# A change to a kernel

A Trainium2 kernel in raw Bass. Each change is traced through the code before it is run; then its result is given, and at the end why.

## The inputs

From the reference program:

~~~python
kernel_name = 'mk_gnn_resnorm_d2_gnn_r32_086d25'
~~~

The reference program's inputs, by name, type and shape:

~~~text
x: float32 [3125, 256]
src: int32 [53125]
dst: int32 [53125]
edge_attr_32: float32 [53125, 32]
edge_type_3: int32 [53125]
L0_gnn_w1q: float32 [256, 256]
L0_gnn_b1q: float32 [256]
L0_gnn_w1k: float32 [256, 256]
L0_gnn_b1k: float32 [256]
L0_gnn_w1v: float32 [256, 256]
L0_gnn_b1v: float32 [256]
L0_gnn_w1s: float32 [256, 256]
L0_gnn_b1s: float32 [256]
L0_gnn_g1: float32 [256]
L0_gnn_be1: float32 [256]
L0_gnn_w2q: float32 [256, 256]
L0_gnn_b2q: float32 [256]
L0_gnn_w2k: float32 [256, 256]
L0_gnn_b2k: float32 [256]
L0_gnn_w2v: float32 [256, 256]
L0_gnn_b2v: float32 [256]
L0_gnn_w2s: float32 [256, 256]
L0_gnn_b2s: float32 [256]
L0_gnn_g2: float32 [256]
L0_gnn_be2: float32 [256]
L1_gnn_W: float32 [3, 3, 256, 256]
L1_gnn_root: float32 [3, 256, 256]
L1_gnn_bias: float32 [3, 256]
L1_gnn_nn_w: float32 [256, 32]
L1_gnn_nn_b: float32 [256]
~~~

## The kernel

This version passes the check below. Parts that the changes do not touch are left out, as marked.

~~~python
from contextlib import ExitStack
import concourse.bass as bass
from concourse import mybir
ALU = mybir.AluOpType
ACT = mybir.ActivationFunctionType
AX = mybir.AxisListType
F32 = mybir.dt.float32
BF16 = mybir.dt.bfloat16
I32 = mybir.dt.int32
P = 128
N, D = 3125, 256
E = 53125
HEADS, HD = 4, 64
VW = HD + 1
ND = 32
# ... lines 16 to 18 left out
NT = -(-N // P)
WPT = P // W
NWP = NT * WPT
NP = NT * P
NTAIL = N - (NT - 1) * P
T = (E + NW * (P - 1)) // P
U = 8
TU = 2 * U
Q = 4
QUADS = TU // Q
RL = 4
TRIPS = T // TU
# ... lines 31 to 36 left out
REC = 36
C_SRC, C_DL, C_SEG = ND, ND + 1, ND + 2
SEG = NREL * W
# ... lines 40 to 45 stand in the diff
MASKED, RESTART, KEEP = 1e30, 1e29, -1e30
assert EP * EJ == E and T == TRIPS * TU and G == GTRIPS * GU and NWP > NW and T % P == 0
class Count:
    def __init__(self, sem):
        self.sem, self.n = sem, 0
    def inc(self, instruction, by=1):
        instruction.then_inc(self.sem, by)
        self.n += by
        return self.n
def live(trip, u, lag):
    return not isinstance(trip, int) or 0 <= trip * U + u - lag < PAIRS
def run_steps(eng, lag, step):
    for u in range(U):
        step(0, u)
    with eng.Fori(1, TRIPS) as trip:
        for u in range(U):
            step(trip, u)
    for u in range(lag):
        step(TRIPS, u)
# ... lines 65 to 71 left out
def build(nc, a, out):
    ctx = ExitStack()
    with ctx:
        def sb(name, shape, dt):
            return ctx.enter_context(nc.sbuf_tensor(name, shape, dt))
        def sem(name):
            return ctx.enter_context(nc.semaphore(name))
# ... lines 79 to 81 left out
        eat_d = dram("edge_attr_T", (TRIPS, P, QUADS * P))
# ... lines 83 to 85 left out
        ident = sb("ident", [P, P], F32)
        before = sb("before", [EP, EP], BF16)
# ... lines 88 to 101 left out
        wts = sb("wts", [P, 2, 4, 2, D], F32)
# ... lines 103 to 106 left out
        bias_kv = sb("bias_kv", [P, 2, 2, D], F32)
        bias_r = sb("bias_r", [P, 3, D], F32)
        nnw = sb("nnw", [P, 2, ND], F32)
        nnwt = sb("nnwt", [P, D], F32)
        ht_flat = sb("ht", [P, 2 * NP], F32)
        ht = ht_flat[:, :].rearrange("p (c n) -> p c n", c=2)
# ... lines 113 to 115 left out
        st = region[:, 0:2 * NP].rearrange("p (c n) -> p c n", c=2)
        qblk = region[:, 2 * NP:2 * NP + NWP * P].rearrange("p (w c m) -> p w c m", c=2, m=2 * W)
        at = 2 * NP + NWP * P
        acc = region[:, at:at + NWP * VW].rearrange("p (w v) -> p w v", v=VW)
# ... lines 120 to 123 left out
        gring = sb("gring", [P, TU // 2, KVW], F32)
# ... lines 125 to 130 left out
        kvrow = rows[:, :].rearrange("p (s k) -> p s k", s=2)
# ... lines 132 to 142 left out
        meta = sort_space(EJ * (REC - ND)).rearrange("p (j r) -> p j r", r=REC - ND)
        onehot_w = sort_space(GU * CG * NW // 2, BF16).rearrange("p (g c w) -> p g c w", g=GU, c=CG)
        rank = sort_space(CG * NW).rearrange("p (c w) -> p c w", c=CG)
        assert sort_at[0] <= REGION
# ... lines 147 to 156 left out
        blank = gring[:, 0:5, :].rearrange("p u k -> p (u k)")[:, 0:UC * REC].rearrange("p (t r) -> p t r", r=REC)
        iota_t = gring[0:NW, 5, 0:T]
        tile_w = ht[:, 0, 0:T]
# ... lines 160 to 168 stand in the diff
        xs = ht_flat[:, behind:behind + 4 * (P + 1)].rearrange("p (s e) -> p s e", e=P + 1)
        behind += 4 * (P + 1)
        assert behind <= 2 * NP
# ... lines 172 to 189 left out
        ntop = sb("ntop", [P, TU], F32)
# ... lines 191 to 193 left out
        bn_t = sb("bn_t", [P, 2, 4], F32)
# ... lines 195 to 199 left out
        bank = [ctx.enter_context(nc.psum_tensor(f"bank{i}", [P, 512], F32)) for i in range(8)]
        s_edges = sem("s_edges")
        s_small = sem("s_small")
        s_wr = [sem(f"s_wr{l}") for l in range(3)]
        s_pool = sem("s_pool")
        s_vec = sem("s_vec")
# ... lines 206 to 211 left out
        s_sea = [sem(f"s_sea{i}") for i in range(GU)]
        s_scat = [sem(f"s_scat{i}") for i in range(GU)]
        s_chunk = [sem(f"s_chunk{i}") for i in range(2)]
# ... lines 215 to 221 stand in the diff
        s_proj = sem("s_proj")
        s_pev = sem("s_pev")
        s_kvo = [sem(f"s_kvo{i}") for i in range(2)]
        s_idx = sem("s_idx")
        s_g = [sem(f"s_g{i}") for i in range(U)]
        s_gate = sem("s_gate")
        s_gatev = sem("s_gatev")
        s_q = [sem(f"s_q{i}") for i in range(RL)]
# ... lines 230 to 233 left out
        s_tr = sem("s_tr")
        s_add = sem("s_add")
# ... lines 236 to 246 left out
        pool_n, vec_n = Count(s_pool), Count(s_vec)
        events = {}
        def event(name):
            if name not in events:
                events[name] = sem("e_" + name)
            return events[name]
        ROWSTEPS = 8
        NPROJ = [NT + 2 * 2 * NB + NT, 2 * 2 * NB + NT]
# ... lines 255 to 257 left out
        def gpsimd_program(g):
            def step(ins):
                return pool_n.inc(ins)
# ... lines 261 to 289 left out
            g.wait_ge(s_blank, 16 * NUC)
# ... lines 291 to 303 left out
            def gather_layer(seq, rows, slot_rows, used, used_base):
                indices = seq * (1 + TRIPS * QUADS)
                def step(trip, u):
                    quad = u // 2
                    if u % 2 == 0:
# ... lines 309 to 314 stand in the diff
                        g.indirect_dma_start(
                            out=slot_rows(i), out_offset=None, in_=rows,
# ... lines 317 to 330 stand in the diff
            g.wait_ge(s_clr, 2)
            g.memset(eat, 1.0).then_inc(s_clr, 1)
            g.wait_ge(s_clr, 3)
# ... lines 334 to 353 left out
        def sync_program(sp):
# ... lines 355 to 358 left out
            for k in range(NUC):
                sp.dma_start(rec_v[:, k * UC:(k + 1) * UC, :], blank).then_inc(s_blank, 16)
            def weights(slot, k, w, done):
                sp.dma_start(wts[:, slot, k, :, :], w.rearrange("(c p) n -> p c n", p=P)).then_inc(done, 16)
            for l in range(2):
                for k, n in enumerate("qkvs"):
                    weights(l, k, a[f"L0_gnn_w{l + 1}{n}"], s_small)
                for t, n in ((bias_q, "b{}q"), (bias_s, "b{}s"), (gamma, "g{}"), (beta, "be{}")):
                    sp.dma_start(t[:, l, :], a["L0_gnn_" + n.format(l + 1)].rearrange("(c p) -> p c", p=P),
                                 allow_slow_non_contiguous=True).then_inc(s_small, 16)
                for k, n in enumerate("kv"):
                    sp.dma_start(bias_kv[:, l, k, :], a[f"L0_gnn_b{l + 1}{n}"].partition_broadcast(P)).then_inc(s_small, 16)
            for l in range(3):
                sp.dma_start(bias_r[:, l, :], a["L1_gnn_bias"][l, :].partition_broadcast(P)).then_inc(s_small, 16)
            sp.dma_start(nnw[:, :, :], a["L1_gnn_nn_w"].rearrange("(c p) j -> p c j", p=P)).then_inc(s_small, 16)
            sp.dma_start(nnwt[ND:ND + 1, :], a["L1_gnn_nn_b"].rearrange("(o f) -> o f", o=1)).then_inc(s_small, 16)
# ... lines 375 to 379 left out
                n = NTAIL if tail else P
                sp.dma_start(xr[0:n, slot, :], a["x"][i * P:i * P + n, :]).then_inc(s_xr[slot], 16)
            sp.wait_ge(event("cleared"), 1)
# ... lines 383 to 392 stand in the diff
                if l == 0:
                    for slot in range(GU):
                        sp.wait_ge(s_scat[slot], 16 * CG * GTRIPS)
                    for k in range(NUC):
# ... lines 397 to 399 left out
                        sp.dma_start(chunk[:, k % 2, :, :], rec_v[:, k * UC:(k + 1) * UC, :]).then_inc(s_chunk[k % 2], 16)
# ... lines 401 to 403 left out
                sp.wait_ge(s_pev, sum(NPROJ[:l + 1]))
                pair_w = {}
                def step(trip, u):
                    t = trip * TU + 2 * u
                    if u % 2 == 0:
                        b = u // 2 % 2
                        wait_freed(sp, s_mask, (l * TRIPS + trip) * QUADS + u // 2 - 1)
                        sp.dma_start(dlb[:, b, :], dlt_d[bass.ds(t, Q), :].rearrange("t p -> (t p)")
                                     .partition_broadcast(P)).then_inc(s_dlb[b], 16)
                        pair_w.update(windows(mybir.EngineType.SP, trip * U + u))
                    wait_freed(sp, s_sc, l * PAIRS + trip * U + u - RL + 1)
                    for k, w in enumerate(pair_w[u % 2]):
                        sp.dma_start(qs[:, 2 * (u % RL) + k, :, :],
                                     qblk[:, bass.ds(w, 1), :, :].rearrange("p o c m -> p (o c) m")).then_inc(s_q[u % RL], 16)
                run_steps(sp, 0, step)
            for i in range(NT):
                load_rows(i, 1, s_add, 4 * 2 * NT + i - 1 if 2 <= i < NT - 1 else (4 * 2 * NT if i < 2 else None))
# ... lines 421 to 425 left out
            for l in range(3):
                def step(trip, u):
                    if u % 2:
                        return
                    quad = u // 2
                    wait_freed(sp, s_ew, l * PAIRS + trip * U + u - 2)
                    sp.dma_start(eat[0:ND, quad % 2, :, :],
                                 eat_d[bass.ds(trip, 1), :, quad * P:(quad + 1) * P]
# ... lines 434 to 441 stand in the diff
                        sp.wait_ge(s_dv, STEPD * (l * NT + i + 1))
                        sp.dma_start(h_d[l + 1][i * P:(i + 1) * P, :], orow[:, i % 4, :]).then_inc(s_ho[l][i % 4], 16)
                    if l == 0:
# ... lines 445 to 450 left out
        def load_relational(sp, l):
            if l == 0:
                sp.wait_ge(s_proj, sum(NPROJ))
            if l == 2:
                sp.wait_ge(s_dn, NT)
            for r in range(NREL):
                sp.dma_start(wts[:, l % 2, r, :, :], a["L1_gnn_W"][l, r, :, :].rearrange("(c p) n -> p c n", p=P))\
                    .then_inc(s_wr[l], 16)
            sp.dma_start(wts[:, l % 2, NREL, :, :], a["L1_gnn_root"][l, :, :].rearrange("(c p) n -> p c n", p=P))\
# ... lines 460 to 469 stand in the diff
                pe.wait_ge(s_ohw, trip * GU + slot + 1)
                pe.matmul(cnt, ones_b[0:EP, :], onehot_w[:, slot, :, :].rearrange("p c w -> p (c w)"),
                          start=False, stop=False).then_inc(s_cntw, 1)
# ... lines 473 to 480 left out
            pe.transpose(bank[5][0:NW, 0:P], tend[:, :], ident[:, :]).then_inc(event("tend_c"), 1)
# ... lines 482 to 500 left out
            for slot in range(GU):
                ranks(0, slot)
            with pe.Fori(1, GTRIPS) as trip:
# ... lines 504 to 509 stand in the diff
                    pe.wait_ge(s_pev, NPROJ[0])
                    for k in range(NUC):
                        pe.wait_ge(s_attrs, k + 1)
                        for b in range(4):
                            if k:
                                pe.wait_ge(s_eatc, 4 * (k - 1) + b + 1)
                            for q in range(4):
                                t = 16 * b + 4 * q
                                ins = pe.transpose(bank[b][:, q * P:(q + 1) * P],
                                                   attrs[:, k % 2, t * ND:(t + 4) * ND], ident[:, :])
                            ins.then_inc(s_unp, 1)
                    pe.wait_ge(s_unv, 3 * NUC)
                    for q in range(T // P):
                        ins = pe.transpose(bank[4][:, q * P:(q + 1) * P], dl_f[:, q * P:(q + 1) * P], ident[:, :])
                    ins.then_inc(event("dl_t"), 1)
                    pe.wait_ge(s_eatc, 4 * NUC)
                    pe.wait_ge(event("dlt"), 1)
                else:
                    pe.wait_ge(s_pev, sum(NPROJ))
                attention_tiles(pe, l)
                pe.wait_ge(event("divided"), l + 1)
                for j in range(NT):
                    if j >= 2:
                        pe.wait_ge(s_add, 4 * (l * NT + j - 1))
# ... lines 534 to 540 stand in the diff
                    pe.wait_ge(s_add, 4 * 2 * NT + i - 1)
                for c in range(2):
                    ins = pe.transpose(bank[i % 2][:, c * P:(c + 1) * P], ht[:, c, i * P:(i + 1) * P], ident[:, :])
                ins.then_inc(s_tr, 1)
# ... lines 545 to 547 left out
            for l in range(3):
                pe.wait_ge(s_ht, NT * (l + 1))
                if l == 0:
                    pe.wait_ge(event("nnwt"), 1)
# ... lines 552 to 582 left out
        def features(pe, i, rows, n):
            if n >= 2:
                pe.wait_ge(s_ht, n - 1)
            for c in range(2):
                ins = pe.transpose(bank[4 + n % 2][:, c * P:(c + 1) * P], rows[:, c * P:(c + 1) * P], ident[:, :])
            ins.then_inc(s_htp, 1)
        def project(pe, l):
            job = sum(NPROJ[:l])
            def free(job):
                if job >= 4:
                    pe.wait_ge(s_pev, job - 3)
                return bank[job % 4]
            if l == 0:
                for i in range(NT):
                    slot = 2 if i == NT - 1 else i % 2
                    pe.wait_ge(s_xr[slot], 16 * (1 if slot == 2 else i // 2 + 1))
                    b = free(job)
                    for c in range(2):
                        ins = pe.transpose(b[:, c * P:(c + 1) * P], xr[:, slot, c * P:(c + 1) * P], ident[:, :])
# ... lines 602 to 610 stand in the diff
                        n = min(512, NP - nb * 512)
                        b = free(job)
                        for kc in range(2):
                            ins = pe.matmul(b[:, 0:n], wts[:, l, k, kc, c * P:(c + 1) * P],
# ... lines 615 to 627 stand in the diff
                if live(trip, u, LAG_S):
                    p, slot, r = tile_of(trip, u, LAG_S)
                    pe.wait_ge(s_q[slot % RL], 32 * (2 * (l * TRIPS + r) + slot // RL + 1))
                    pe.wait_ge(s_kt, at + p + 1)
                    wait_freed(pe, s_top, 2 * (at + p - 1))
                    for k in range(2):
                        for c in range(2):
                            ins = pe.matmul(bank[2 + slot % 2][c * 2 * W:(c + 1) * 2 * W, k * P:(k + 1) * P],
                                            qs[:, 2 * (slot % RL) + k, c, :], kt[:, slot % 2, k, c * P:(c + 1) * P],
                                            start=True, stop=True)
                    ins.then_inc(s_sc, 1)
                if live(trip, u, 0):
                    p, slot, r = tile_of(trip, u, 0)
                    pe.wait_ge(s_g[slot], 32 * (l * TRIPS + r + 1))
                    wait_freed(pe, s_kt, at + p - 1)
                    for k in range(2):
                        for c in range(2):
                            ins = pe.transpose(bank[slot % 2][:, (2 * k + c) * P:(2 * k + c + 1) * P],
                                               kv_slot(2 * slot + k)[:, c * P:(c + 1) * P], ident[:, :])
                    ins.then_inc(s_ktp, 1)
                if live(trip, u, LAG_WT):
                    p, slot, r = tile_of(trip, u, LAG_WT)
                    pe.wait_ge(s_e, at + p + 1)
                    wait_freed(pe, s_es, at + p - 1)
                    for k in range(2):
                        ins = pe.transpose(bank[4 + slot % 2][:, k * P:(k + 1) * P], et[:, 2 * (slot % RL) + k, 0:P], ident[:, :])
                    ins.then_inc(s_ep, 1)
                if live(trip, u, LAG_O):
                    p, slot, r = tile_of(trip, u, LAG_O)
                    pe.wait_ge(s_es, at + p + 1)
                    wait_freed(pe, s_acc, 2 * (at + p - 1))
                    for k in range(2):
                        for h in range(HEADS):
                            ins = pe.matmul(bank[6 + slot % 2][h * W:(h + 1) * W, k * VW:(k + 1) * VW],
                                            es[:, slot % 2, k, h * W:(h + 1) * W],
                                            kv_slot(2 * slot + k)[:, D + h * VW:D + (h + 1) * VW], start=True, stop=True)
                    ins.then_inc(s_o, 1)
            run_steps(pe, LAG_O, step)
        def relation_tiles(pe, l):
            at = l * PAIRS
            def step(trip, u):
                if live(trip, u, 0):
                    p, slot, r = tile_of(trip, u, 0)
                    b = slot // 2 % 2
                    if slot % 2 == 0:
                        pe.wait_ge(s_eat[b], 16 * (quads_before(l * TRIPS + r, slot) + 1))
                    wait_freed(pe, s_prod, at + p - RL + 1)
                    for k in range(2):
                        ins = pe.matmul(bank[slot % RL][:, k * D:(k + 1) * D], eat[:, b, 2 * (slot % 2) + k, :], nnwt[:, :],
                                        start=True, stop=True)
                    ins.then_inc(s_ew, 1)
                if live(trip, u, LAG_SUM):
                    p, slot, r = tile_of(trip, u, LAG_SUM)
                    if slot % 2 == 0:
                        pe.wait_ge(s_oh, QUADS * (l * TRIPS + r) + slot // 2 + 1)
                    pe.wait_ge(s_msg, at + p + 1)
                    wait_freed(pe, s_racc, 2 * (at + p - RL + 1))
                    b = bank[RL + slot % RL]
                    for k in range(2):
                        one = oh[:, slot // 2 % 2, 2 * (slot % 2) + k, :]
                        if l == 0:
                            pe.matmul(b[0:SEG, 4 * SEG + k:4 * SEG + k + 1], one, ones_f[:, :], start=True, stop=True)
                        for c in range(2):
                            ins = pe.matmul(b[:, (2 * k + c) * SEG:(2 * k + c + 1) * SEG],
                                            msg[:, slot % 2, (2 * k + c) * P:(2 * k + c + 1) * P], one, start=True, stop=True)
                    ins.then_inc(s_sp, 1)
            run_steps(pe, LAG_SUM, step)
        def scalar_program(act):
            ea_v = a["edge_attr_32"].rearrange("(p j) c -> p j c", p=EP)
            def staging(trip, slot):
# ... lines 698 to 700 left out
                act.dma_start(stage[:, slot, :, 0:ND], ea_v[:, bass.ds(g * CG, CG), :]).then_inc(s_sea[slot], 16)
                act.wait_ge(s_row, ROWSTEPS * (g + 1))
                act.copy(stage[:, slot, :, ND:REC], meta[:, bass.ds(g * CG, CG), :]).then_inc(s_stage, 1)
                act.copy(stage_row[:, slot, :], row_e[:, bass.ds(g * CG, CG)]).then_inc(s_stage, 1)
# ... lines 705 to 709 left out
            for b in range(4 * NUC):
                if b % 4 == 0:
                    k = b // 4
                    act.wait_ge(s_chunk[k % 2], 16 * (k // 2 + 1))
                    if k == 0:
                        act.wait_ge(s_pev, NPROJ[0])
# ... lines 716 to 737 stand in the diff
                act.wait_ge(s_htp, n + 1)
                act.copy(ht[:, :, i * P:(i + 1) * P], bank[4 + n % 2][:, 0:2 * P].rearrange("p (c n) -> p c n", c=2))\
                    .then_inc(s_ht, 1)
# ... lines 741 to 754 left out
        def attention_acts(act, l):
            at = l * PAIRS
            def step(trip, u):
                if live(trip, u, 0):
                    p, slot, r = tile_of(trip, u, 0)
                    act.wait_ge(s_ktp, at + p + 1)
                    wait_freed(act, s_sc, at + p - 1)
                    act.copy(kt[:, slot % 2, :, :].rearrange("p k m -> p (k m)"), bank[slot % 2][:, :]).then_inc(s_kt, 1)
                if live(trip, u, LAG_S):
                    p, slot, r = tile_of(trip, u, LAG_S)
                    wait_freed(act, s_acc, 2 * (at + p - RL + 1))
                    for k in range(2):
                        act.wait_ge(s_top, 2 * (at + p) + k + 1)
                        ins = act.activation(et[:, 2 * (slot % RL) + k, :], xs[:, 2 * (slot % 2) + k, :], ACT.Exp,
                                             bias=ntop[:, 2 * slot + k:2 * slot + k + 1], scale=-1.0)
                    ins.then_inc(s_e, 1)
                if live(trip, u, LAG_WT):
                    p, slot, r = tile_of(trip, u, LAG_WT)
                    act.wait_ge(s_ep, at + p + 1)
                    wait_freed(act, s_o, at + p - 1)
                    act.copy(es[:, slot % 2, :, :].rearrange("p k m -> p (k m)"), bank[4 + slot % 2][:, 0:2 * P]).then_inc(s_es, 1)
            run_steps(act, LAG_WT, step)
        def vector_program(v):
            def step(ins):
                return vec_n.inc(ins)
            def after():
                v.wait_ge(s_vec, vec_n.n)
            def tell(name, ins):
                ins.then_inc(event(name), 1)
                told[name] = told.get(name, 0) + 1
                v.wait_ge(event(name), told[name])
# ... lines 786 to 791 left out
            after()
            step(v.tensor_copy(part_dl[:, :], part_m[:, :]))
            step(v.tensor_copy(meta[:, :, 1], int_e[:, :]))
            after()
            step(v.scalar_tensor_tensor(meta[:, :, 2], typ_e[:, :], float(W), meta[:, :, 1], ALU.mult, ALU.add))
# ... lines 797 to 805 stand in the diff
                v.tensor_tensor(onehot_w[:, slot, :, :],
                                win_f[:, bass.ds(g * CG, CG)].unsqueeze(2).to_broadcast([EP, CG, NW]),
                                iota_w[0:EP, :].unsqueeze(1).to_broadcast([EP, CG, NW]), ALU.is_equal).then_inc(s_ohw, 1)
# ... lines 809 to 818 left out
            step(v.tensor_reduce(cnt_w[:, :], bank[6][:, 0:CG * NW].rearrange("p (c w) -> p w c", c=CG), AX.X, ALU.add))
            after()
            step(v.tensor_scalar(tiles_i[:, :], cnt_w[:, :], float(P - 1), None, ALU.add))
            after()
# ... lines 823 to 844 left out
            def rows_of(trip, slot):
# ... lines 846 to 854 left out
                v.tensor_tensor(rank[:, :, :], rank[:, :, :], onehot_w[:, slot, :, :], ALU.mult).then_inc(s_row, 1)
# ... lines 856 to 858 left out
                v.tensor_reduce(pos_f[:, :], rank[:, :, :], AX.X, ALU.add).then_inc(s_row, 1)
# ... lines 860 to 871 left out
                rows_of(0, slot)
            with v.Fori(1, GTRIPS) as trip:
                for slot in range(GU):
# ... lines 875 to 882 stand in the diff
                        for t, c in ((src_i, C_SRC), (dl_f, C_DL), (seg_f, C_SEG)):
                            v.tensor_copy(t[:, k * UC:(k + 1) * UC], chunk[:, k % 2, :, c]).then_inc(s_unv, 1)
                    v.wait_ge(event("dl_t"), 1)
# ... lines 886 to 895 stand in the diff
                after()
                step(v.reciprocal(rden[:, :], rden[:, :]))
                after()
                tell("divided", v.tensor_tensor(acc[:, :, 0:HD], acc[:, :, 0:HD],
                                                rden[:, :].unsqueeze(2).to_broadcast([P, NWP, HD]), ALU.mult))
                for j in range(NT):
                    v.wait_ge(s_tr, l * NT + j + 1)
                    for h in range(HEADS):
                        o = st[h % 2 * HD:(h % 2 + 1) * HD, h // 2, j * P:(j + 1) * P].rearrange("p (w d) -> p w d", d=W)
                        v.tensor_tensor(o, bank[j % 2][0:HD, :].rearrange("p (w h d) -> p w h d", h=HEADS, d=W)[:, :, h, :],
                                        o, ALU.add).then_inc(s_add, 1)
                v.wait_ge(s_add, 4 * (l + 1) * NT)
                for c in range(2):
                    for nb in range(NB):
                        n = min(512, N - nb * 512)
                        step(v.bn_stats(stats[:, c, nb, :], st[:, c, nb * 512:nb * 512 + n]))
                after()
                for c in range(2):
                    step(v.bn_aggr(mv[:, c, :], stats[:, c, :, :].rearrange("p b s -> p (b s)")))
                after()
                tell("var", v.tensor_scalar(bn_t[:, :, 0], mv[:, :, 1], EPS, None, ALU.add))
                v.wait_ge(event("std"), l + 1)
                step(v.reciprocal(bn_t[:, :, 1], bn_t[:, :, 1]))
                after()
                step(v.tensor_tensor(bn_t[:, :, 2], bn_t[:, :, 1], gamma[:, l, :], ALU.mult))
                after()
# ... lines 922 to 930 stand in the diff
                v.wait_ge(s_xr[slot], 16 * (2 if slot == 2 else NT // 2 + i // 2 + 1))
                v.tensor_tensor(x1[:, i, :], bank[i % 2][:, 0:D], xr[:, slot, :], ALU.add).then_inc(s_add, 1)
            v.wait_ge(s_add, 4 * 2 * NT + NT)
            layer_norm(v, step, after, tell, 0)
            v.wait_ge(s_clr, 3)
            for l in range(3):
                related(v, l)
                if l == 0:
                    v.wait_ge(event("cnt"), 1)
                    step(v.tensor_scalar(inv_t[:, :, :].rearrange("p r i -> p (r i)"), bank[7][:, 0:NREL * NT], 1.0, None, ALU.max))
                    after()
                    step(v.reciprocal(inv_t[:, :, :], inv_t[:, :, :]))
                    after()
                for i in range(NT):
# ... lines 945 to 951 left out
                    v.tensor_tensor(o, bank[b][:, 0:D], bias_r[:, l, :], ALU.add).then_inc(s_dv, 1)
                    for r in range(NREL):
                        p = bank[b + (r + 1) // 2][:, (r + 1) % 2 * D:((r + 1) % 2 + 1) * D]
                        v.wait_ge(s_dv, STEPD * n + r + 1)
                        v.scalar_tensor_tensor(o, p, inv_t[:, r, i:i + 1], o, ALU.mult, ALU.add).then_inc(s_dv, 1)
                    if l == 2:
                        v.wait_ge(s_dv, STEPD * (n + 1))
                        step(v.tensor_tensor(x1[:, i, :], x1[:, i, :], o, ALU.add))
            after()
            layer_norm(v, step, after, tell, 1)
        def layer_norm(v, step, after, tell, n):
            for i in range(NT):
                step(v.bn_stats(ln_st[:, i, :], x1[:, i, :]))
            after()
            for i in range(NT):
                step(v.bn_aggr(ln_mv[:, i, :], ln_st[:, i, :]))
            after()
            tell("ln_var", v.tensor_scalar(ln_sd[:, :, 0], ln_mv[:, :, 1], EPS, None, ALU.add))
            v.wait_ge(event("ln_std"), n + 1)
            step(v.reciprocal(ln_sd[:, :, 1], ln_sd[:, :, 1]))
            after()
# ... lines 973 to 979 stand in the diff
                for i in range(NT):
                    v.wait_ge(s_proj, job + 1)
# ... lines 982 to 987 stand in the diff
                    v.wait_ge(s_proj, job + 1)
                    for k in range(2):
                        ins = v.tensor_scalar(qblk[k * HD:(k + 1) * HD, nb * 512 // W:(nb * 512 + n) // W, c, k * W:(k + 1) * W],
                                              bank[job % 4][k * HD:(k + 1) * HD, 0:n].rearrange("p (w d) -> p w d", d=W),
                                              bias_q[k * HD:(k + 1) * HD, l, c:c + 1], -SCALE, ALU.add, ALU.mult)
                        if k == 0:
                            vec_n.inc(ins)
                    ins.then_inc(s_pev, 1)
                    job += 1
            v.wait_ge(s_vec, vec_n.n)
            for c in range(2):
                for nb in range(NB):
                    n = min(512, NP - nb * 512)
                    v.wait_ge(s_proj, job + 1)
# ... lines 1002 to 1018 stand in the diff
            v.tensor_copy(gidx[:, slot // 2, :], src_i[:, bass.ds((r + 1) * TU + slot // 2 * Q, Q)]).then_inc(s_idx, 1)
        def attended(v, l):
            at = l * PAIRS
            pair_w = {}
            def old_top(p, slot, k):
                i = 2 * slot + k
                wait_freed(v, s_top, 2 * (at + p) + k)
                v.tensor_tensor(xs[:, 2 * (slot % 2) + k, P:P + 1], ntop[:, (i - 1) % TU:(i - 1) % TU + 1],
                                restart[:, bass.ds(2 * p + k, 1)], ALU.max).then_inc(s_old, 1)
            def new_top(p, slot, r, k):
                i = 2 * slot + k
                x = xs[:, 2 * (slot % 2) + k, :]
                if k == 0:
                    if slot % 2 == 0:
                        v.wait_ge(s_mask, QUADS * (l * TRIPS + r) + slot // 2 + 1)
# ... lines 1034 to 1036 left out
                v.tensor_tensor_reduce(x[:, 0:P], bank[2 + slot % 2][:, k * P:(k + 1) * P],
                                       mask[:, slot // 2 % 2, 2 * (slot % 2) + k, :],
                                       1.0, x[:, P:P + 1], ALU.add, ALU.min, ntop[:, i:i + 1]).then_inc(s_top, 1)
            def add_sums(p, slot, k):
# ... lines 1041 to 1044 left out
                v.scalar_tensor_tensor(o, o, et[:, 2 * (slot % RL) + k, P:P + 1],
                                       bank[6 + slot % 2][:, k * VW:(k + 1) * VW], ALU.mult, ALU.add).then_inc(s_acc, 1)
            def step(trip, u):
                scored, summed = live(trip, u, LAG_S), live(trip, u, LAG_ACC)
                ps, slot_s, rs = tile_of(trip, u, LAG_S)
                pa, slot_a, ra = tile_of(trip, u, LAG_ACC)
                if summed and slot_a % 2 == 0:
                    pair_w.update(windows(mybir.EngineType.DVE, pa))
                if scored:
                    wait_freed(v, s_e, at + ps - 1)
                    old_top(ps, slot_s, 0)
                if summed:
                    add_sums(pa, slot_a, 0)
                if scored:
                    new_top(ps, slot_s, rs, 0)
                if summed:
                    add_sums(pa, slot_a, 1)
                if scored:
                    old_top(ps, slot_s, 1)
                if summed and slot_a % 2:
                    next_indices(v, slot_a, ra)
                if u % 2 == 0 and live(trip, u, 0):
                    b = u // 2 % 2
                    v.wait_ge(s_dlb[b], 16 * (quads_before(l * TRIPS + trip, u) + 1))
                    v.tensor_scalar(mask[:, b, :, :].rearrange("p t e -> p (t e)"), dlb[:, b, :], part_dl[:, 0:1], MASKED,
                                    ALU.not_equal, ALU.mult).then_inc(s_mask, 1)
                if scored:
                    new_top(ps, slot_s, rs, 1)
            run_steps(v, LAG_ACC, step)
        def related(v, l):
            at = l * PAIRS
            pair_w = {}
            def step(trip, u):
                if u % 2 == 0 and live(trip, u, 0):
                    b = u // 2 % 2
                    wait_freed(v, s_sp, at + trip * U + u - 2)
                    v.tensor_tensor(oh[:, b, :, :],
                                    seg_f[:, bass.ds(trip * TU + 2 * u, Q)].unsqueeze(2).to_broadcast([P, Q, SEG]),
                                    iota_seg[:, :].unsqueeze(1).to_broadcast([P, Q, SEG]), ALU.is_equal).then_inc(s_oh, 1)
                if live(trip, u, 0):
                    p, slot, r = tile_of(trip, u, 0)
                    v.wait_ge(s_g[slot], 32 * ((2 + l) * TRIPS + r + 1))
                    v.wait_ge(s_ew, at + p + 1)
                    wait_freed(v, s_msg, at + p - 1)
                    v.tensor_tensor(prod[:, slot % 2, :], bank[slot % RL][:, :],
                                    gring_r[:, 2 * slot:2 * slot + 2, :].rearrange("p k f -> p (k f)"), ALU.mult).then_inc(s_prod, 1)
                    if slot % 2:
                        next_indices(v, slot, r)
                if live(trip, u, LAG_RACC):
                    p, slot, r = tile_of(trip, u, LAG_RACC)
                    b = bank[RL + slot % RL]
                    v.wait_ge(s_sp, at + p + 1)
                    if slot % 2 == 0:
                        pair_w.update(windows(mybir.EngineType.DVE, p))
                    for k, w in enumerate(pair_w[slot % 2]):
                        if l == 0:
                            wait_freed(v, s_rc, 2 * (at + p) + k)
                            c = cnt_t[:, bass.ds(w, 1)]
                            v.tensor_tensor(c, c, b[0:SEG, 4 * SEG + k:4 * SEG + k + 1], ALU.add).then_inc(s_rc, 1)
                        wait_freed(v, s_racc, 2 * (at + p) + k)
                        if l and k == 0 and isinstance(trip, int) and p == 0:
                            v.wait_ge(s_clr, 3 + l * NT)
                        o = racc[:, :, bass.ds(w * W, W)]
                        v.tensor_tensor(o, o, b[:, 2 * k * SEG:2 * (k + 1) * SEG].rearrange("p (s d) -> p s d", d=W), ALU.add)\
                            .then_inc(s_racc, 1)
            first_indices(v)
            run_steps(v, LAG_RACC, step)
        block = ctx.enter_context(nc.Block())
# ... lines 1113 to 1140 left out
~~~

## The check

Each version is built for the chip and then run in the instruction-level simulator with its race detector on. The run must end, and the outputs must be finite and agree with the reference within bounds. A version can fail by a data race, a semaphore race, a deadlock, NaN or inf, wrong values, a read of memory that it has not written, or a refusal by the build. The simulator fills memory that was never written with NaN and refuses most reads of bytes that still belong to an earlier tile.

## Change 1, to the kernel above

~~~diff
--- before.py
+++ after.py
@@ -40,6 +40,7 @@
 KVW = D + HEADS * VW
 UC = 64
 NUC = T // UC
+EO = 8
 NB = -(-NP // 512)
 EPS = 1e-5
 SCALE = HD ** -0.5
@@ -160,9 +161,9 @@
         ended = ht[0:NW, 1, 0:T // 2].bitcast(BF16)
         attrs = ht_flat[:, 0:2 * UC * ND].rearrange("p (s m) -> p s m", s=2)
         behind = TU // 2 * KVW
-        eat_out = ht_flat[:, behind:behind + 8 * P].rearrange("p (s m) -> p s m", s=2)
+        eat_out = gring[:, :, :].rearrange("p u k -> p (u k)")[:, 0:EO * 4 * P].rearrange("p (s m) -> p s m", s=EO)
         et = ht_flat[:, behind:behind + 2 * RL * (P + 1)].rearrange("p (s e) -> p s e", e=P + 1)
-        assert 2 * UC * ND <= behind and 2 * RL * (P + 1) >= 8 * P
+        assert 2 * UC * ND <= behind
         behind += 2 * RL * (P + 1)
         dlt_out = ht_flat[:, behind:behind + T // 2].bitcast(BF16).rearrange("p (q e) -> p q e", e=P)
         behind += T // 2
@@ -215,7 +216,7 @@
         s_unv = sem("s_unv")
         s_attrs = sem("s_attrs")
         s_unp = sem("s_unp")
-        s_eato = [sem(f"s_eato{i}") for i in range(2)]
+        s_eato = [sem(f"s_eato{i}") for i in range(EO)]
         s_eatc = sem("s_eatc")
         s_dlt = sem("s_dlt")
         s_xr = [sem(f"s_xr{i}") for i in range(3)]
@@ -309,6 +310,8 @@
                         g.wait_ge(s_idx, indices + 1 if isinstance(trip, int) else indices + 1 + (trip - 1) * QUADS + quad + 1)
                     if not isinstance(trip, int):
                         g.wait_ge(used, used_base + trip * U + u - U + 1)
+                    elif seq == 1 and u == U // 2:
+                        g.wait_ge(s_proj, sum(NPROJ))
                     g.sem_inc(s_gate)
                     for k in range(2):
                         i = 2 * u + k
@@ -317,14 +320,20 @@
                             in_offset=bass.IndirectOffsetOnAxis(ap=gidx[:, quad, i % Q:i % Q + 1], axis=0)).then_inc(s_g[u], 16)
                 run_steps(g, 0, step)
             for l in range(2):
+                if l:
+                    g.wait_ge(s_tr, NT)
+                    g.memset(acc, 0.0).then_inc(event("acc_cleared"), 1)
                 g.wait_ge(event("tables"), l + 1)
+                if l == 0:
+                    for i in range(EO):
+                        g.wait_ge(s_eato[i], 16 * 4 * NUC // EO)
                 for slot in range(2):
                     g.wait_ge(s_kvo[slot], 16 * ((NT + 1 - slot) // 2) * (l + 1))
                 if l:
                     g.wait_ge(s_o, l * PAIRS)
                 g.sem_inc(s_gate)
                 gather_layer(l, kv_d[l], kv_slot, s_o, l * PAIRS)
-            g.wait_ge(event("normed"), 2)
+            g.wait_ge(event("normed"), 2 * NB)
             g.wait_ge(s_tr, 2 * NT)
             g.memset(racc, 0.0).then_inc(s_clr, 1)
             g.memset(cnt_t[:, :], 0.0).then_inc(s_clr, 1)
@@ -383,10 +392,7 @@
             for i in range(NT):
                 load_rows(i, 0, s_proj, i - 1 if 2 <= i < NT - 1 else None)
             for l in range(2):
-                if l == 0:
-                    kv_base = NT + 4 * NB
-                else:
-                    kv_base = NPROJ[0] + 4 * NB
+                kv_base = NT if l == 0 else NPROJ[0]
                 for i in range(NT):
                     sp.wait_ge(s_pev, kv_base + i + 1)
                     sp.dma_start(kv_d[l][i * P:(i + 1) * P, :], kvrow[:, i % 2, :]).then_inc(s_kvo[i % 2], 16)
@@ -434,8 +440,8 @@
                                  .rearrange("o (q j) e -> (o j) q e", q=Q)).then_inc(s_eat[quad % 2], 16)
                 if l == 0:
                     sp.wait_ge(s_clr, 3)
-                    for i in range(2):
-                        sp.wait_ge(s_eato[i], 16 * NUC * 2)
+                    for i in range(EO):
+                        sp.wait_ge(s_eato[i], 16 * 4 * NUC // EO)
                 run_steps(sp, 0, step)
                 if l < 2:
                     for i in range(NT):
@@ -460,10 +466,6 @@
                 .then_inc(s_wr[l], 16)
         def tensor_program(pe):
             pe.wait_ge(event("consts"), 1)
-            pe.wait_ge(s_small, 16 * 25)
-            for c in range(2):
-                ins = pe.transpose(bank[7][0:ND, c * P:(c + 1) * P], nnw[:, c, :], ident[:, :])
-            ins.then_inc(event("nnw"), 1)
             cnt = bank[6][:, 0:CG * NW]
             pe.matmul(cnt, ones_b[0:EP, :], zeros_b[:, :], start=True, stop=False)
             def count(trip, slot):
@@ -504,6 +506,10 @@
                 for slot in range(GU):
                     ranks(trip, slot)
             pe.wait_ge(s_row, ROWSTEPS * G)
+            pe.wait_ge(s_small, 16 * 25)
+            for c in range(2):
+                ins = pe.transpose(bank[7][0:ND, c * P:(c + 1) * P], nnw[:, c, :], ident[:, :])
+            ins.then_inc(event("nnw"), 1)
             for l in range(2):
                 project(pe, l)
                 if l == 0:
@@ -534,7 +540,7 @@
                     for k in range(WPT):
                         ins = pe.transpose(bank[j % 2][0:HD, k * P:(k + 1) * P], acc[:, WPT * j + k, 0:HD], ident[:, :])
                     ins.then_inc(s_tr, 1)
-            pe.wait_ge(event("leaky"), 2)
+            pe.wait_ge(event("leaky"), 2 * NB)
             pe.wait_ge(s_add, 4 * 2 * NT)
             for i in range(NT):
                 if i >= 2:
@@ -602,9 +608,15 @@
                     ins.then_inc(s_proj, 1)
                     job += 1
                 pe.wait_ge(s_pev, NT)
-            else:
-                pe.wait_ge(event("leaky"), 1)
-                pe.wait_ge(s_add, 4 * NT)
+            for i in range(NT):
+                if l:
+                    pe.wait_ge(event("leaky"), i * P // 512 + 1)
+                b = free(job)
+                for kc in range(2):
+                    ins = pe.matmul(b[:, :].rearrange("p (k n) -> p k n", k=2), ht[:, kc, i * P:(i + 1) * P],
+                                    wts[:, l, 1:3, kc, :], start=kc == 0, stop=kc == 1)
+                ins.then_inc(s_proj, 1)
+                job += 1
             for k in (0, 3):
                 for c in range(2):
                     for nb in range(NB):
@@ -615,13 +627,6 @@
                                             ht[:, kc, nb * 512:nb * 512 + n], start=kc == 0, stop=kc == 1)
                         ins.then_inc(s_proj, 1)
                         job += 1
-            for i in range(NT):
-                b = free(job)
-                for kc in range(2):
-                    ins = pe.matmul(b[:, :].rearrange("p (k n) -> p k n", k=2), ht[:, kc, i * P:(i + 1) * P],
-                                    wts[:, l, 1:3, kc, :], start=kc == 0, stop=kc == 1)
-                ins.then_inc(s_proj, 1)
-                job += 1
         def attention_tiles(pe, l):
             at = l * PAIRS
             def step(trip, u):
@@ -716,22 +721,23 @@
                     act.copy(attrs[:, k % 2, :].rearrange("p (t c) -> p t c", c=ND), chunk[:, k % 2, :, 0:ND])\
                         .then_inc(s_attrs, 1)
                 act.wait_ge(s_unp, b + 1)
-                if b >= 2:
-                    act.wait_ge(s_eato[b % 2], 16 * (b // 2))
-                act.copy(eat_out[:, b % 2, :], bank[b % 4][:, :]).then_inc(s_eatc, 1)
+                if b >= EO:
+                    act.wait_ge(s_eato[b % EO], 16 * (b // EO))
+                act.copy(eat_out[:, b % EO, :], bank[b % 4][:, :]).then_inc(s_eatc, 1)
                 act.wait_ge(s_eatc, b + 1)
-                act.dma_start(eat_d[b, :, :], eat_out[:, b % 2, :]).then_inc(s_eato[b % 2], 16)
-            for i in range(2):
-                act.wait_ge(s_eato[i], 16 * 2 * NUC)
+                act.dma_start(eat_d[b, :, :], eat_out[:, b % EO, :]).then_inc(s_eato[b % EO], 16)
             for l in range(2):
                 attention_acts(act, l)
                 act.wait_ge(event("var"), l + 1)
                 act.activation(bn_t[:, :, 1], bn_t[:, :, 0], ACT.Sqrt).then_inc(event("std"), 1)
                 act.wait_ge(event("affine"), l + 1)
                 act.wait_ge(s_proj, sum(NPROJ[:l + 1]))
-                for c in range(2):
-                    ins = act.activation(ht[:, c, :], st[:, c, :], ACT.Identity, bias=bn_t[:, c, 3:4], scale=bn_t[:, c, 2:3])
-                ins.then_inc(event("normed"), 1)
+                for nb in range(NB):
+                    block = slice(nb * 512, min(NP, (nb + 1) * 512))
+                    for c in range(2):
+                        ins = act.activation(ht[:, c, block], st[:, c, block], ACT.Identity, bias=bn_t[:, c, 3:4],
+                                             scale=bn_t[:, c, 2:3])
+                    ins.then_inc(event("normed"), 1)
             act.wait_ge(event("ln_var"), 1)
             act.activation(ln_sd[:, :, 1], ln_sd[:, :, 0], ACT.Sqrt).then_inc(event("ln_std"), 1)
             def copy_features(i, n):
@@ -797,9 +803,6 @@
             step(v.tensor_scalar(int_e[:, :], dst_e[:, :], W.bit_length() - 1, None, ALU.logical_shift_right))
             after()
             step(v.tensor_copy(win_f[:, :], int_e[:, :]))
-            v.wait_ge(event("nnw"), 1)
-            v.wait_ge(s_small, 16 * 25)
-            tell("nnwt", v.tensor_copy(nnwt[0:ND, :], bank[7][0:ND, 0:D]))
             after()
             def one_hot(trip, slot):
                 g = trip * GU + slot
@@ -875,8 +878,11 @@
                     one_hot(trip, slot)
                 for slot in range(GU):
                     rows_of(trip, slot)
+            v.wait_ge(event("nnw"), 1)
+            v.wait_ge(s_small, 16 * 25)
+            tell("nnwt", v.tensor_copy(nnwt[0:ND, :], bank[7][0:ND, 0:D]))
             for l in range(2):
-                projected(v, l)
+                projected(v, tell, l)
                 if l == 0:
                     for k in range(NUC):
                         v.wait_ge(s_chunk[k % 2], 16 * (k // 2 + 1))
@@ -886,10 +892,13 @@
                     tell("dlt", v.tensor_copy(dlt_out[:, :, :].rearrange("t q p -> t (q p)"), bank[4][:, 0:T]))
                     v.wait_ge(s_unp, 4 * NUC)
                     v.wait_ge(s_unv, 3 * NUC)
-                first_indices(v)
-                step(v.memset(ntop[:, :], 0.0))
-                tell("tables", v.memset(acc, 0.0))
-                after()
+                    first_indices(v)
+                    v.wait_ge(s_idx, 1)
+                    tell("tables", v.memset(ntop[:, :], 0.0))
+                    step(v.memset(acc, 0.0))
+                    after()
+                else:
+                    v.wait_ge(event("acc_cleared"), 1)
                 attended(v, l)
                 v.wait_ge(s_acc, (l + 1) * T)
                 step(v.tensor_scalar(rden[:, :], acc[:, :, HD], 1e-30, None, ALU.max))
@@ -922,9 +931,10 @@
                 step(v.tensor_tensor(bn_t[:, :, 3], mv[:, :, 0], bn_t[:, :, 2], ALU.mult))
                 after()
                 tell("affine", v.tensor_tensor(bn_t[:, :, 3], beta[:, l, :], bn_t[:, :, 3], ALU.subtract))
-                v.wait_ge(event("normed"), l + 1)
-                step(v.scalar_tensor_tensor(ht[:, 0, :], ht[:, 0, :], 0.1, ht[:, 0, :], ALU.mult, ALU.max))
-                tell("leaky", v.scalar_tensor_tensor(ht[:, 1, :], ht[:, 1, :], 0.1, ht[:, 1, :], ALU.mult, ALU.max))
+                for nb in range(NB):
+                    block = ht[:, :, nb * 512:min(NP, (nb + 1) * 512)]
+                    v.wait_ge(event("normed"), l * NB + nb + 1)
+                    v.scalar_tensor_tensor(block, block, 0.1, block, ALU.mult, ALU.max).then_inc(event("leaky"), 1)
             for i in range(NT):
                 slot = 2 if i == NT - 1 else i % 2
                 v.wait_ge(s_tr, 2 * NT + i + 1)
@@ -973,7 +983,7 @@
             for i in range(NT):
                 v.tensor_scalar(x1[:, i, :], x1[:, i, :], ln_mv[:, i, 0:1], ln_sd[:, i, 1:2], ALU.subtract, ALU.mult)\
                     .then_inc(s_ln, 1)
-        def projected(v, l):
+        def projected(v, tell, l):
             job = sum(NPROJ[:l])
             if l == 0:
                 v.wait_ge(event("cleared"), 1)
@@ -982,6 +992,21 @@
                     v.tensor_copy(ht[:, :, i * P:(i + 1) * P], bank[job % 4][:, 0:2 * P].rearrange("p (c n) -> p c n", c=2))\
                         .then_inc(s_pev, 1)
                     job += 1
+            for i in range(NT):
+                v.wait_ge(s_proj, job + 1)
+                done = 16 * (l * ((NT + 1 - i % 2) // 2) + i // 2)
+                if done:
+                    v.wait_ge(s_kvo[i % 2], done)
+                vec_n.inc(v.tensor_tensor(kvrow[:, i % 2, 0:D], bank[job % 4][:, 0:D], bias_kv[:, l, 0, :], ALU.add))
+                v.wait_ge(s_vec, vec_n.n)
+                v.tensor_tensor(kvrow[:, i % 2, D:].rearrange("p (h v) -> p h v", v=VW)[:, :, 0:HD],
+                                bank[job % 4][:, D:2 * D].rearrange("p (h v) -> p h v", v=HD),
+                                bias_kv[:, l, 1, :].rearrange("p (h v) -> p h v", v=HD), ALU.add).then_inc(s_pev, 1)
+                job += 1
+            if l:
+                first_indices(v)
+                v.wait_ge(s_idx, 1 + TRIPS * QUADS + 1)
+                tell("tables", v.memset(ntop[:, :], 0.0))
             for c in range(2):
                 for nb in range(NB):
                     n = min(512, NP - nb * 512)
@@ -1002,17 +1027,6 @@
                     v.tensor_scalar(st[:, c, nb * 512:nb * 512 + n], bank[job % 4][:, 0:n], bias_s[:, l, c:c + 1], None, ALU.add)\
                         .then_inc(s_pev, 1)
                     job += 1
-            for i in range(NT):
-                v.wait_ge(s_proj, job + 1)
-                done = 16 * (l * ((NT + 1 - i % 2) // 2) + i // 2)
-                if done:
-                    v.wait_ge(s_kvo[i % 2], done)
-                vec_n.inc(v.tensor_tensor(kvrow[:, i % 2, 0:D], bank[job % 4][:, 0:D], bias_kv[:, l, 0, :], ALU.add))
-                v.wait_ge(s_vec, vec_n.n)
-                v.tensor_tensor(kvrow[:, i % 2, D:].rearrange("p (h v) -> p h v", v=VW)[:, :, 0:HD],
-                                bank[job % 4][:, D:2 * D].rearrange("p (h v) -> p h v", v=HD),
-                                bias_kv[:, l, 1, :].rearrange("p (h v) -> p h v", v=HD), ALU.add).then_inc(s_pev, 1)
-                job += 1
         def first_indices(v):
             v.tensor_copy(gidx[:, :, :].rearrange("p q i -> p (q i)"), src_i[:, 0:TU]).then_inc(s_idx, 1)
         def next_indices(v, slot, r):
~~~

### Trace

1. The diff, in order.
 - `EO = 8`. `eat_out` moves from `ht_flat` to `gring`, with eight slots. `s_eato` grows from 2 to 8 semaphores.
 - `gather_layer`: seq 1 gets a wait at `u == U // 2`.
 - Pool: `acc` memset for l=1, `s_eato` waits for l=0, `normed` raised to `2 * NB`.
 - SP: `kv_base`, and the `s_eato` waits of the relational stage.
 - PE: the `nnw` transpose (bank 7) moves behind the ranks; kv jobs precede q/s jobs; `leaky` counts change.
 - ACT: ring of eight, end wait removed, `normed` per block.
 - DVE: `nnwt` copy moves, `tables` split, `leaky` per block, `projected` reordered.

2. Constants. qblk's `(w c m)` with c=2, m=2W fills NWP*P, so 4W=128, W=32, NWP=100. NT=25, NP=3200, NB=7. Taking NW=98 (98 windows of 32 cover 3125), T=(53125+98*127)//128=512, so NUC=8, TRIPS=32, PAIRS=256. NPROJ=[25+28+25, 28+25]=[78, 53]. KVW=256+260=516.

3. `eat_out` fit. `gring` has 8*516=4128 floats and the view takes 8*512=4096. It is SBUF, written by ACT, sent by DMA. Is older `gring` data still in use? `blank` reads end at `s_blank`, which Pool awaits at `16 * NUC` ahead of the scatters; SP awaits all `s_scat`, then loads `chunk`, and ACT awaits `s_chunk` before its first copy. `iota_t` belongs to the sort that yields the scattered positions. Closed by that chain.

4. The ring itself. b runs 0..31. b=8 waits `s_eato[0]` ≥16, b=31 waits `s_eato[7]` ≥48. Each slot is sent 4 times, total 64; Pool and SP wait `16 * 4 * NUC // EO` = 64. Each slot has one DMA outstanding, so the Trainium skill's DMA warning about two transfers sharing one semaphore does not bite.

5. Does the removed ACT end wait expose `et`? It used to protect `et`, which shared bytes with `eat_out`. `et` now has `ht_flat` from `behind` alone. The layer 0 gathers that overwrite `gring` come after Pool's eight waits. `attrs`, 4096 floats below 4128, is released by `v.wait_ge(s_unp, 4 * NUC)` before `tables`.

6. `nnw`. Bank 7 is written after `pe.wait_ge(s_row, ROWSTEPS * G)`, so DVE has finished the row steps. DVE's own wait on `nnw` is behind its whole row loop, so there is no cycle. The `s_small` total is 2*(4+4+2)+3+2=25, matching `16 * 25`, before `project` on PE and before `projected` on DVE. Bank 7 is next written in attention, behind PE's wait on `dlt`, which DVE tells after `nnwt`. `win_f` still has its `after()`.

7. Job order. PE l=0: x jobs 0..24, kv 25..49, q 50..63, s 64..77. DVE: x, kv, q, s, the same. l=1: kv 78..102, then q/s 103..130. PE's `free(78)` asks `s_pev` ≥75, already met; job 82 asks 79, the first kv eviction. No cycle.

8. `kvrow` handoff. SP waits `NT + i + 1` in l=0: 26 to 50. In l=1 it waits 79 to 103. DVE waits on slot reuse: l=0, i=2 wants 16; l=1, i=0 wants 16*13, i=1 wants 16*12; the last, i=24, wants 16*(13+12)=400, while slot 0 finally reaches 416, Pool's value. The K half is completed by the `s_vec` wait before the V half raises `s_pev`.

9. SP used to pass `s_pev` ≥78 before loading `chunk`; now it passes 50. Does `chunk` overlay bytes still read or written by q/s? Its declaration and lines 397 to 399 are left out. ACT waits `s_pev` only after the chunk landed, which protects `attrs` in `ht`; a chunk over `ht` would have no sense there, and one over `st` or `qblk` would have destroyed projected data in the old order. No overlap is shown.

10. `leaky`. DVE nb waits `normed` ≥ l*7+nb+1, then increments. PE l=1 tile i waits i*128//512+1: tiles 0..3 want 1, tile 4 wants 2, tile 24 wants 7. Tile columns sit wholly in one 512 block, and q/s start after 7. ACT writes block nb+1 while DVE works on block nb: the columns differ for both c. The operand is 3-D in SBUF, input and output identical, which is legal.

11. PE's removed `s_add` wait for l=1 protected banks 0 and 1. DVE runs `v.wait_ge(s_add, 4 * (l + 1) * NT)` before any leaky increment, so `leaky` ≥1 implies it. The later totals, `leaky` 14 and `normed` 14, cover the `ht` transposes and the `racc` clear over region bytes.

12. `acc` in l=1. Pool waits `s_tr` ≥25: every layer 0 transpose of `acc` is done, and those followed `divided`, after DVE's last access. DVE waits `acc_cleared` before `attended`. Pool had issued all layer 0 gathers, so that wait is reachable. In l=0 DVE clears `acc` itself and `after()` completes it.

13. Early `tables` in l=1. `first_indices` makes `s_idx` 129+1=130, equal to both the DVE wait `1 + TRIPS * QUADS + 1` and Pool's `indices + 1`. Old gathers had finished reading `gidx`, since PE awaited `s_g` and DVE awaited the sums. `ntop` is no longer read by ACT for the same reason, and `tell` completes the memset.

14. Do early layer 1 gathers overwrite `ht` while PE projects q/s? Trip 0, u=0..3 fill slots 0..7; u=4 waits `s_proj` ≥131, all reads of `ht` done. `gring` holds TU//2=8 slots and `behind` reserves eight in `ht`. The body of `kv_slot` is left out; the split at u=4 agrees with `gring` holding the first eight. `xs` and `et` are written only after DVE has evicted every job. Later trips follow in program order. SP's `s_kvo` completions at 416 and 384 precede the first gather, so the DRAM rows are landed.

15. PE order u=4 against Pool: the q/s jobs need only DVE evictions, and DVE needs nothing from Pool until `acc_cleared`, which Pool raises before `tables`. No cycle. Local names `block` in the two engine programs do not touch the later outer `block`.

16. Weighing: no fault follows from the printed lines. The riskiest new access is the layer 1 gather under the running q/s projection, closed by `g.wait_ge(s_proj, sum(NPROJ))` at u=4. The remaining doubts are the hidden placements of `kv_slot` and `chunk`. The forecast is a pass.

Verdict before the run: it passes the check (chance of passing: 80 in 100).

### Result

The version passed the check.

## Why change 1 passed

A near version deadlocked:

~~~text
DeadlockException: Deadlock detected!
simulate(): machine quiescent with 54 timeline(s) still parked — deadlock:
  core 0 I-1409: parked on SemWait { wait: SyncWait { sync_type: semaphore, id: 126, ant_name: Some("s_attrs"), wait_mode: sem_ge_imm, wait_value: Some(1), wait_reg: None }, receive_overhead_ns: 0 }
  core 0 I-306: parked on SemWait { wait: SyncWait { sync_type: semaphore, id: 202, ant_name: Some("e_tables"), wait_mode: sem_ge_imm, wait_value: Some(1), wait_reg: None }, receive_overhead_ns: 8 }
[cut]
~~~

From that version to this one (the hunks that bear on the fault; 6 others are left out):

~~~diff
--- before.py
+++ after.py
@@ -986,4 +993,19 @@
                         .then_inc(s_pev, 1)
                     job += 1
+            for i in range(NT):
+                v.wait_ge(s_proj, job + 1)
+                done = 16 * (l * ((NT + 1 - i % 2) // 2) + i // 2)
+                if done:
+                    v.wait_ge(s_kvo[i % 2], done)
+                vec_n.inc(v.tensor_tensor(kvrow[:, i % 2, 0:D], bank[job % 4][:, 0:D], bias_kv[:, l, 0, :], ALU.add))
+                v.wait_ge(s_vec, vec_n.n)
+                v.tensor_tensor(kvrow[:, i % 2, D:].rearrange("p (h v) -> p h v", v=VW)[:, :, 0:HD],
+                                bank[job % 4][:, D:2 * D].rearrange("p (h v) -> p h v", v=HD),
+                                bias_kv[:, l, 1, :].rearrange("p (h v) -> p h v", v=HD), ALU.add).then_inc(s_pev, 1)
+                job += 1
+            if l:
+                first_indices(v)
+                v.wait_ge(s_idx, 1 + TRIPS * QUADS + 1)
+                tell("tables", v.memset(ntop[:, :], 0.0))
             for c in range(2):
                 for nb in range(NB):
~~~

The change moves the kv jobs ahead of the q and s jobs on PE and deletes the old eviction loop. It could most easily break if DVE did not evict in PE's order. The re-added `kvrow` loop in `projected`, ending in `.then_inc(s_pev, 1)`, keeps it right: 25 + 25 + 28 = 78 increments, which is `NPROJ[0]`.

The near version has no such loop. DVE evicts 25 x jobs and takes the next 28 jobs as q and s, so `s_pev` ends at 53. PE may issue job 56, which asks 53, but job 57 asks 54 and PE parks. ACT needs `act.wait_ge(s_pev, NPROJ[0])`, 78, before its first copy into `attrs`, so `s_attrs` stays 0.

The message shows a wait for `s_attrs` at 1. It is likely SP's wait before reusing a `chunk` slot, in left-out lines, since PE cannot pass its own wait for 78. DVE then lacks a later chunk and does not reach `tell("tables", ...)`. The wait on `e_tables` at 1 is Pool's `g.wait_ge(event("tables"), l + 1)` for layer 0. The rule comes from the code: the increments that can be reached must meet the awaited value.

The trace in hindsight. The forecast was right. Step 7 decided it: it set PE's jobs 25 to 49 as kv against DVE's evictions in the same order; step 8 tied the `kvrow` handoff to 26 to 50 and 79 to 103. Recounted: NPROJ 78 and 53, 25 small loads, ring waits up to 48 and totals of 64, kv totals 416 and 384, `s_idx` 130.

Step 2 assumed NW=98. Steps 3, 9 and 14 rested partly on left-out lines: `iota_t`'s use, where `chunk` lies, and the body of `kv_slot`. The pass settles these for the simulator's check, not for the chip. The near run concerns the eviction loop; it tests neither the `gring` overlay nor the early gathers.

To carry over. When a producer's job order is changed over a shared ring of banks, list the consumer's evictions in the same order and sum their increments against every wait on that semaphore, including waits on other engines.
